# A change to a kernel

A Trainium2 kernel in raw Bass. Each change is traced through the code before it is run; then its result is given, and at the end why.

## The inputs

From the reference program:

~~~python
kernel_name = 'mk_vit_tower_d1_tok_img768_r4_b7b4ca'
~~~

The reference program's inputs, by name, type and shape:

~~~text
x: float32 [16, 3, 96, 96]
L0_tok_W: float32 [192, 768]
L0_tok_b: float32 [192]
L0_attn_w_in: float32 [192, 768]
L0_attn_b_in: float32 [768]
L0_attn_w_filt: float32 [64, 192]
L0_attn_b_filt: float32 [192]
L0_attn_w_short: float32 [192, 1, 3]
L0_attn_b_short: float32 [192]
L0_attn_w_out: float32 [192, 192]
L0_attn_b_out: float32 [192]
L0_ffn_router_w: float32 [192, 8]
L0_ffn_router_b: float32 [8]
L0_ffn_w1: float32 [8, 192, 288]
L0_ffn_b1: float32 [8, 288]
L0_ffn_w2: float32 [8, 288, 192]
L0_ffn_b2: float32 [8, 192]
~~~

## The kernel

This version passes the check below. Parts that the changes do not touch are left out, as marked.

~~~python
import math
import concourse.bass as bass
from concourse import mybir
from contextlib import ExitStack
D = 192
DA, DB = 128, 64
IMAGES, SEQ = 16, 36
TOK = IMAGES * SEQ
TT = [(s, min(128, TOK - s)) for s in range(0, TOK, 128)]
NT = len(TT)
PIX = 768
KP = PIX // 128
PAIRS = IMAGES // 2
PTOK = 2 * SEQ
POINTS = 54
PF = 2 * POINTS
HALF = TOK // 2
HIM = IMAGES // 2
TAPS = 64
E = 8
HID = 288
HC = E * HID // 128
UNITS = HC // 2
REST = 6
NARROW = 2 * UNITS - 4
EXPERT = [u - (u > REST) for u in range(UNITS)]
GATE_COL = [(192, 128), (320, 128), (448, 128), (576, 128), (704, 64)]
P_BZA, P_BZB, P_BV1A, P_BV2A, P_BV2B, P_WSA, P_WSB, P_BSA, P_BSB, P_B1 = 0, 1, 2, 3, 4, 5, 8, 11, 12, 13
NPAR = P_B1 + HC
GATE_LOW = 32
GROWS = GATE_LOW + 2 * E
CHUNKS = [(0, 1), (2, 3, 4)]
EPS = 1e-5
W2_STEPS = {1: 3, 5: 4, 9: 5}
LOW_STEPS = {1: 0, 2: 1, 14: 4, 16: 5}
LN2_STEPS = {4: 2, 5: 3, 6: 4}
NORM_LAG = 4
ROUTE_STEP = 16
GATE_STEPS = {8: 0, 26: 1}
MERGE_STEP = 4
PIECES = 6
W1P = HC * 128 // PIECES
W2P = HC // PIECES
WARM = 8
BROW = 96
XROWS = BROW + 1
ROOTED = 3
FIRST = (0, 3, KP)
GE_RING, RING = 5, 6
TR2_BANK = (4, 2, 4, 5, 4)
MERGE_BANK = (2, 3, 2, 3, 4)
TR2_LAG = 7
HIGH_LAG, DOWN_LAG, TAKE_LAG = 2, 5, 4
# ... lines 54 to 57 left out
def columns(pack):
    at, found = 0, {}
    for name, width in pack.items():
        found[name] = slice(at, at + width)
        at += width
    return found
def build(nc, xt, tokw, win, binx, rows128, rows65, rows108, late128, b2, w1, w2, c_sel, out):
    f32, f32r, u32 = mybir.dt.float32, mybir.dt.float32r, mybir.dt.uint32
    ALU, ACT, AX = mybir.AluOpType, mybir.ActivationFunctionType, mybir.AxisListType
    ctx = ExitStack()
    with ctx:
        def sb(name, shape, dt=f32):
            return ctx.enter_context(nc.sbuf_tensor(name, shape, dt))
        def sem(name):
            return ctx.enter_context(nc.semaphore(name))
# ... lines 73 to 82 left out
        at = columns(ROWS128)
        ident_s, par_s, iota_s, rb_s = (pk128[:, at[n]] for n in ("ident", "par", "iota", "rb"))
        rw_s = pk128[:, at["rw"]].rearrange("p (a e) -> p a e", a=2)
        at = columns(ROWS65)
        waug_s = pk65[:, at["waug"]]
        basis_s = pk65[:, at["basis"]].rearrange("p (a r) -> p a r", a=2)
        at = columns(ROWS108)
        fwd_s = pk108[:XROWS, at["fwd"]]
        inv_s = pk108[:, at["inv"]].rearrange("p (a t) -> p a t", a=2)
        at = columns(LATE128)
        woa_s, wob_s = pkl[:, at["wo_a"]], pkl[:, at["wo_b"]]
        rw_hl = sb("rw_hl", [128, 2, 2, E], f32r)
        stage = sb("stage", [128, PIECES, 2 * W1P])
        w1_h = sb("w1_h", [128, 2, HC * 128], f32r)
        w1_l = sb("w1_l", [128, HC * 128], f32r)
        stage2 = sb("stage2", [128, PIECES, W2P * D])
        w2_hl = sb("w2_hl", [128, HC, 2, D], f32r)
        b2_s = sb("b2_s", [GROWS, D])
        b2_hl = sb("b2_hl", [128, D], f32r)
        sel_r = sb("sel_r", [128, 2 * 128], f32r)
        eps_s = sb("eps_s", [128, 1])
        scrap = sb("scrap", [128, 4])
        minus_half = sb("minus_half", [128, 1])
        euler = sb("euler", [128, E * len(CHUNKS[-1])])
        idle = sb("idle", [128, 512], mybir.dt.bfloat16)
        h_s = sb("h_s", [128, NT, D])
        h2_both = sb("h2_both", [128, 2, NT, D])
        h2_s = h2_both[:, 0]
        st = [sb(f"st{n}", [128, NT, 6]) for n in range(2)]
        mv = [sb(f"mv{n}", [128, NT, 2]) for n in range(2)]
        sd = [sb(f"sd{n}", [128, NT]) for n in range(2)]
        rs = [sb(f"rs{n}", [128, NT]) for n in range(2)]
        nb = sb("nb", [128, NT])
        xn = sb("xn", [128, NT, 2 * DA])
        xt32 = sb("xt32", [128, 2, TOK])
        xth = sb("xth", [128, 2, TOK], f32r)
        xtl = sb("xtl", [128, 2, TOK], f32r)
        spec_s = sb("spec_s", [PF, 2, D])
        xp_h = sb("xp_h", [128, 2, 2, D], f32r)
        xp_l = sb("xp_l", [128, 2, 2, D], f32r)
        fwd_h = sb("fwd_h", [XROWS, PF], f32r)
        fwd_l = sb("fwd_l", [XROWS, PF], f32r)
        p_s = [x_s[:PF, n * PAIRS * D:(n + 1) * PAIRS * D].rearrange("p (g d) -> p g d", d=D) for n in range(2)]
        zs_a = sb("zs_a", [DA, 2, HALF])
        zs_b = sb("zs_b", [128, 2, HALF])
        u_a = g_a = zs_a
        u_b = sb("u_b", [DB, 2, HALF])
# ... lines 130 to 143 left out
        dl = sb("dl", [128, NT, E])
        ex = sb("ex", [128, NT, E])
        m1 = sb("m1", [128, NT, E])
        m2 = sb("m2", [128, NT, E])
        mk = sb("mk", [128, NT, E])
        em = sb("em", [128, NT, E])
        se = sb("se", [128, NT])
        re = sb("re", [128, NT])
        gt = sb("gt", [128, NT, E])
        ghl = sb("ghl", [128, NT, 2 * GATE_LOW])
        gT = sb("gT", [128, NT * 128], f32r)
        CW = max(sum(TT[t][1] for t in ts) for ts in CHUNKS)
        ge = x_s[:, :GE_RING * CW].rearrange("p (r c) -> p r c", c=CW)
        gm = x_s[:, GE_RING * CW:(GE_RING + 2) * CW].rearrange("p (r c) -> p r c", c=CW)
        gmhl = sb("gmhl", [128, RING, 2 * CW], f32r)
        bank = [ctx.enter_context(nc.psum_tensor(f"bank{i}", [128, 512], f32)) for i in range(8)]
        ld_win, ld_128, ld_65, ld_108, ld_late, ld_b2, ld_binx, ld_sel, stored = map(
            sem, ["ld_win", "ld_128", "ld_65", "ld_108", "ld_late", "ld_b2", "ld_binx", "ld_sel", "stored"])
        ld_w1, ld_w2 = ([sem(f"ld_{n}_{q}") for q in range(PIECES)] for n in ("w1", "w2"))
        ld_x0, ld_tokw = ([sem(f"ld_{n}_{k}") for k in range(len(FIRST) - 1)] for n in ("x0", "tokw"))
        ld_x = [sem(f"ld_x{t}") for t in range(NT)]
        tok_done, spec_mm, tr_done, px_done, fwd_done, gate_mm, wo_done = map(
            sem, ["tok_done", "spec_mm", "tr_done", "px_done", "fwd_done", "gate_mm", "wo_done"])
        xp_blank, bias_hi, bias_lo, px_lo, fwd_hi, fwd_lo = map(
            sem, ["xp_blank", "bias_hi", "bias_lo", "px_lo", "fwd_hi", "fwd_lo"])
        tr2_done, rt_done, gtr_done, up_done, gb_done, down_done, unit_done = map(
            sem, ["tr2_done", "rt_done", "gtr_done", "up_done", "gb_done", "down_done", "unit_done"])
        w1_first, win_hi, w1_hi, w2_hi, sm_hi, win_lo, sm_lo = map(
            sem, ["w1_first", "win_hi", "w1_hi", "w2_hi", "sm_hi", "win_lo", "sm_lo"])
        w1_lo, w2_lo = ([sem(f"{n}_lo_{q}") for q in range(PIECES)] for n in ("w1", "w2"))
        idle_set, powers_set, no_gates_set = sem("idle_set"), sem("powers_set"), sem("no_gates_set")
        b2_blank, sel_blank, ghl_blank, second_blank, folded = map(
            sem, ["b2_blank", "sel_blank", "ghl_blank", "second_blank", "folded"])
        eps_set, lg_set, spec_ev, h_ready, h2_ready, ones_set = map(
            sem, ["eps_set", "lg_set", "spec_ev", "h_ready", "h2_ready", "ones_set"])
        xt_ready, nb_ready = sem("xt_ready"), sem("nb_ready")
        eps_added = [sem(f"eps_added{k}") for k in (1, 2)]
        stat, var_ready, sd_ready, rs_ready, xn_ready, hi_ready, split = (
            [sem(f"{n}{k}") for k in (1, 2)] for n in
            ("stat", "var_ready", "sd_ready", "rs_ready", "xn_ready", "hi_ready", "split"))
        px_ev, spec_mul, silu_done, gate_done, xs_mid, xs_step, yt_done = map(
            sem, ["px_ev", "spec_mul", "silu_done", "gate_done", "xs_mid", "xs_step", "yt_done"])
        inv_done, y_done = ([sem(f"{n}_{k}") for k in "ab"] for n in ("inv_done", "y_done"))
        lg_ev = [sem("lg_ev_0"), sem("lg_ev_1")]
        taken, half_taken = sem("taken"), sem("half_taken")
        mx_ready, dl_ready, ix_ready, best, exp_done, sum_ready, ghl_ready, gT_ready = map(
            sem, ["mx_ready", "dl_ready", "ix_ready", "best", "exp_done", "sum_ready", "ghl_ready", "gT_ready"])
        gelu_done, gm_done, gmh_done, gml_done, gml_pool = map(
            sem, ["gelu_done", "gm_done", "gmh_done", "gml_done", "gml_pool"])
        steps = [(c, j) for c in range(len(CHUNKS)) for j in range(HC)]
        NS = len(steps)
        def rest_of(i):
            c, j = steps[i]
            return 2 * c + j % 2 if j // 2 == REST else None
        def taken_by(u):
            return sum(len(CHUNKS[v // UNITS]) for v in range(u + 1))
        def tile_order(c):
            return CHUNKS[c][-1:] + CHUNKS[c][:-1] if c else CHUNKS[c]
        def by_act(c, k):
            return c == len(CHUNKS) - 1 and k == 1
        def unit_bank(u, t):
            if stacks(t):
                return bank[4 + u % 2], 0
            if u >= UNITS:
                return bank[2 * (u % 2) + t - CHUNKS[-1][0]], 0
            return bank[u % 2], (t - CHUNKS[u // UNITS][0]) * D
        def low_made(i):
            if HC <= i < 2 * NARROW:
                return gml_pool, i - HC + 1
            return gml_done, i + 1 if i < HC else i + 1 - (2 * NARROW - HC)
        def wide(u, t):
            return UNITS <= u < NARROW and not stacks(t)
        def spread_bank(r, w):
            return bank[2 + r][:, :w] if r < 2 else bank[5 - r % 2][:, D:D + w]
        def gates_bank(c, w):
            return bank[5][:GROWS, D:D + w] if c else bank[3][:GROWS, :w]
        def stacked(u, t):
            return stacks(t) and u < 2 * UNITS - 1
        def chunk_cols(c):
            s = TT[CHUNKS[c][0]][0]
            return s, sum(TT[t][1] for t in CHUNKS[c])
        def piece1(q):
            return stage[:, q, :].rearrange("p (a n) -> p a n", a=2)
        def piece2(q):
            return stage2[:, q, :].rearrange("p (j d) -> p j d", d=D)
        def transposed(b, rows):
            return bank[b][:, :256].rearrange("p (a c) -> p a c", a=2)[:, :, :rows]
        def stacks(t):
            return 2 * TT[t][1] <= 128
        def high_cols(c, t):
            s, n = TT[t]
            at = s - chunk_cols(c)[0]
            return slice(at, at + n)
        def low_cols(c, t):
            w, last = chunk_cols(c)[1], CHUNKS[c][-1]
            if not stacks(last):
                shift = w
            elif t == last:
                shift = TT[last][1]
            else:
                shift = w + TT[last][1]
            at = high_cols(c, t)
            return slice(at.start + shift, at.stop + shift)
        def tile_of(token):
            return token // 128
        block = ctx.enter_context(nc.Block())
        @block.sync
        def _(sp):
            def load_x(t):
                s, n = TT[t]
                c = slice(KP * s, KP * (s + n))
                sp.dma_start(x_s[:, c], xt[:, c]).then_inc(ld_x[t], 16)
            for k in range(len(FIRST) - 1):
                c = slice(FIRST[k] * 128, FIRST[k + 1] * 128)
                sp.dma_start(x_s[:, c], xt[:, c]).then_inc(ld_x0[k], 16)
            load_x(1)
            load_x(2)
            load_x(3)
            sp.dma_start(win_s[:, :, :], win).then_inc(ld_win, 16)
            load_x(4)
            sp.dma_start(pk65[:, :], rows65).then_inc(ld_65, 16)
            sp.dma_start(pk108[:, :], rows108).then_inc(ld_108, 16)
            for q in range(2):
                sp.dma_start(stage[:, q, :], w1[:, q, :]).then_inc(ld_w1[q], 16)
            sp.dma_start(pkl[:, :], late128).then_inc(ld_late, 16)
            sp.dma_start(b2_s[:, :], b2).then_inc(ld_b2, 16)
            for q in range(2, PIECES):
                sp.dma_start(stage[:, q, :], w1[:, q, :]).then_inc(ld_w1[q], 16)
            for q in range(PIECES):
                sp.dma_start(stage2[:, q, :], w2[:, q, :]).then_inc(ld_w2[q], 16)
            for c in range(len(CHUNKS)):
                for k, t in enumerate(tile_order(c)):
                    if not by_act(c, k):
                        s, n = TT[t]
                        sp.wait_ge(taken, taken_by((c + 1) * UNITS - 2) + k + 1)
                        sp.dma_start(out[s:s + n, :], h2_s[:n, t, :]).then_inc(stored, 16)
            sp.wait_ge(stored, 16 * NT)
        @block.gpsimd
        def _(pool):
# ... lines 283 to 288 left out
            g.memset(xp_l[:].bitcast(f32), 0.0).then_inc(xp_blank, 1)
            g.memset(b2_hl[:, :].bitcast(f32), 0.0).then_inc(b2_blank, 1)
            g.memset(sel_r[:, :].bitcast(f32), 0.0).then_inc(sel_blank, 1)
            g.memset(gT[:, :].bitcast(f32), 0.0).then_inc(no_gates_set, 1)
            g.memset(ghl[:, :, :], 0.0).then_inc(ghl_blank, 1)
            g.memset(h2_both[:, 1], 0.0).then_inc(second_blank, 1)
            def low_w1(q):
                if q == 0:
                    pool.wait_ge(w1_first, 1)
                else:
                    pool.wait_ge(w1_hi, q)
                c = slice(q * W1P, (q + 1) * W1P)
                g.tensor_tensor(w1_l[:, c], piece1(q)[:, 0], w1_h[:, 0, c].bitcast(f32), ALU.subtract).then_inc(w1_lo[q], 1)
                pool.wait_ge(w1_lo[q], 1)
                g.tensor_tensor(w1_h[64:128, 1, c], piece1(q)[64:128, 1], w1_h[64:128, 1, c].bitcast(f32),
                                ALU.subtract).then_inc(w1_lo[q], 1)
                pool.wait_ge(w1_lo[q], 2)
            def low_w2(q):
                pool.wait_ge(w2_hi, q + 1)
                c = slice(q * W2P, (q + 1) * W2P)
                g.tensor_tensor(w2_hl[:, c, 1, :], piece2(q), w2_hl[:, c, 0, :].bitcast(f32), ALU.subtract).then_inc(w2_lo[q], 1)
            def small_lows():
                pool.wait_ge(sm_hi, 2)
                g.tensor_tensor(rw_hl[:, 0, 1, :], rw_s[:, 0], rw_hl[:, 0, 0, :].bitcast(f32), ALU.subtract).then_inc(sm_lo, 1)
                pool.wait_ge(sm_lo, 1)
                g.tensor_tensor(rw_hl[64:128, 1, 0, :], rw_s[64:128, 1], rw_hl[64:128, 1, 0, :].bitcast(f32),
                                ALU.subtract).then_inc(sm_lo, 1)
                pool.wait_ge(sm_lo, 2)
                g.tensor_tensor(b2_hl[GATE_LOW:GROWS, :], b2_s[GATE_LOW:GROWS, :], b2_hl[GATE_LOW:GROWS, :].bitcast(f32),
                                ALU.subtract).then_inc(sm_lo, 1)
                pool.wait_ge(sm_lo, 3)
            def inverse_deviation(n, t):
                rows = TT[t][1]
                pool.wait_ge(eps_added[n], t - ROOTED + 1 if n == 0 else t + 1)
                g.tensor_tensor(rs[n][:rows, t:t + 1], mv[n][:rows, t, 1:2], minus_half[:rows, :], ALU.pow).then_inc(rs_ready[n], 1)
                if n == 1:
                    pool.wait_ge(rs_ready[n], t + 1)
                    g.tensor_scalar(nb[:rows, t:t + 1], mv[n][:rows, t, 0:1], rs[n][:rows, t:t + 1], -1.0, ALU.mult,
                                    ALU.mult).then_inc(nb_ready, 1)
            def exponentials(c):
                ts = CHUNKS[c]
                w = slice(ts[0], ts[-1] + 1)
                pool.wait_ge(dl_ready, c + 1)
                powers_of = euler[:, :len(ts) * E].rearrange("p (t e) -> p t e", e=E)
                g.tensor_tensor(ex[:, w, :], powers_of, dl[:, w, :], ALU.pow).then_inc(exp_done, 1)
            def short(h):
                im = slice(h * HIM, (h + 1) * HIM)
                for tap in range(2):
                    for k, xs in enumerate((xs_a, xs_b)):
                        sv = xs[:, :].rearrange("p (b l) -> p b l", l=SEQ)[:, im, :]
                        ov = outer[h][k][tap].rearrange("p (b l) -> p b l", l=SEQ)
                        if tap == 0:
                            pool.wait_ge(xs_mid, 2 * h + k + 1)
                            dst, src = sv[:, :, 1:], ov[:, :, :-1]
                        else:
                            pool.wait_ge(xs_step, 4 * h + k + 1)
                            dst, src = sv[:, :, :-1], ov[:, :, 1:]
                        g.tensor_tensor(dst, dst, src, ALU.add).then_inc(xs_step, 1)
            pool.wait_ge(sel_blank, 1)
            pool.dma_start(sel_r[:2 * E, :], c_sel).then_inc(ld_sel, 16)
            pool.wait_ge(ld_binx, 16)
            pool.wait_ge(xp_blank, 2)
            pool.wait_ge(second_blank, 1)
            pool.wait_ge(bias_hi, 1)
            g.tensor_tensor(xp_l[BROW:XROWS].rearrange("p r q d -> p (r q) d"), bin_s[BROW:XROWS, None, :].broadcast_to([1, 4, D]),
                            xp_h[BROW:XROWS].rearrange("p r q d -> p (r q) d").bitcast(f32), ALU.subtract).then_inc(bias_lo, 1)
            pool.wait_ge(bias_lo, 1)
            pool.wait_ge(ld_w1[0], 16)
            pool.wait_ge(xn_ready[0], 6)
            g.tensor_copy(w1_h[:, :, :W1P], piece1(0)).then_inc(w1_first, 1)
            pool.wait_ge(powers_set, 1)
            inverse_deviation(0, 3)
            pool.wait_ge(fwd_hi, 1)
            g.tensor_tensor(fwd_l[:, :], fwd_s, fwd_h[:, :].bitcast(f32), ALU.subtract).then_inc(fwd_lo, 1)
            inverse_deviation(0, 4)
            pool.wait_ge(xn_ready[0], 2 * NT)
            low_w1(0)
            short(0)
# ... lines 367 to 381 left out
            def low(i):
                c = steps[i][0]
                ts = CHUNKS[c]
                pool.wait_ge(gmh_done, i + 1)
                r = rest_of(i)
                whole = ge[:, i % GE_RING] if r is None else gm[:, r % 2]
                for run in (ts[:-1], ts[-1:]):
                    src = slice(high_cols(c, run[0]).start, high_cols(c, run[-1]).stop)
                    dst = slice(low_cols(c, run[0]).start, low_cols(c, run[-1]).stop)
                    last = g.tensor_tensor(gmhl[:, i % RING, dst], whole[:, src],
                                           gmhl[:, i % RING, src].bitcast(f32), ALU.subtract)
                last.then_inc(gml_pool, 1)
            for i in range(HC, 2 * NARROW):
                low(i)
        @block.scalar
        def _(act):
            for k in range(len(FIRST) - 1):
                c = slice(FIRST[k], FIRST[k + 1] + (FIRST[k + 1] == KP))
                act.dma_start(tokw_s[:, c, :], tokw[:, c, :]).then_inc(ld_tokw[k], 16)
            act.dma_start(bin_s[BROW:XROWS, :], binx).then_inc(ld_binx, 16)
            act.dma_start(pk128[:, :], rows128).then_inc(ld_128, 16)
            def cut_high(dst, src, done):
                nc.scalar.activation(dst, src, ACT.Copy).then_inc(done, 1)
            def deviation(t):
                rows = TT[t][1]
                act.wait_ge(var_ready[0], t + 1)
                nc.scalar.activation(sd[0][:rows, t:t + 1], mv[0][:rows, t, 1:2], ACT.Sqrt,
                                     bias=eps_s[:rows, :]).then_inc(sd_ready[0], 1)
            def high_w1(q):
                act.wait_ge(ld_w1[q], 16)
                cut_high(w1_h[:, :, q * W1P:(q + 1) * W1P], piece1(q), w1_hi)
            def high_w2(q):
                act.wait_ge(ld_w2[q], 16)
                cut_high(w2_hl[:, q * W2P:(q + 1) * W2P, 0, :], piece2(q), w2_hi)
            def cut_tile(n, t, done, b):
                s, rows = TT[t]
                act.wait_ge(done, t + 1)
                nc.scalar.activation(xth[:, :, s:s + rows], transposed(b, rows), ACT.Copy).then_inc(hi_ready[n], 1)
            def keep(t, b):
                s, rows = TT[t]
                nc.scalar.activation(xt32[:, :, s:s + rows], transposed(b, rows), ACT.Copy).then_inc(xt_ready, 1)
            tables = [ACT.Sqrt, ACT.Silu, ACT.Gelu]
            def load_table(function):
                nc.scalar.activation(scrap[:, tables.index(function)][:, None], eps_s[:, :], function)
            def filter_spectrum():
                act.wait_ge(spec_mm, 1)
                nc.scalar.activation(spec_s[:, :, :], bank[5][:PF, :2 * D].rearrange("p (a d) -> p a d", a=2),
                                     ACT.Copy).then_inc(spec_ev, 1)
            act.wait_ge(eps_set, 1)
            load_table(ACT.Sqrt)
            act.wait_ge(ld_binx, 16)
            act.wait_ge(xp_blank, 1)
            cut_high(xp_h[BROW:XROWS].rearrange("p r q d -> p (r q) d"), bin_s[BROW:XROWS, None, :].broadcast_to([1, 4, D]), bias_hi)
            deviation(0)
            deviation(1)
            act.wait_ge(ld_win, 16)
            cut_high(win_h[:, 0, :], win_s[:, 0, :], win_hi)
            deviation(2)
# ... lines 440 to 447 left out
            def taps(h):
                act.wait_ge(xt_ready, (3, NT)[h])
                if h == 0:
                    act.wait_ge(tok_done, NT)
                c = slice(h * HALF, (h + 1) * HALF)
                for k, (xs, x, w, bias, rows) in enumerate(((xs_a, xt32[:, 0], P_WSA, P_BSA, DA),
                                                            (xs_b, xt32[:DB, 1], P_WSB, P_BSB, DB))):
                    nc.scalar.activation(xs[:, c], x[:, c], ACT.Identity, bias=par_s[:rows, bias:bias + 1],
                                         scale=par_s[:rows, w + 1:w + 2])
                    nc.scalar.activation(outer[h][k][0], x[:, c], ACT.Copy, scale=par_s[:rows, w:w + 1])
                    nc.scalar.activation(outer[h][k][1], x[:, c], ACT.Copy, scale=par_s[:rows, w + 2:w + 3]).then_inc(xs_mid, 1)
            def normalise(t):
                rows = TT[t][1]
                act.wait_ge(nb_ready, t + 1)
                nc.scalar.activation(xn[:rows, t, :DA], h2_s[:rows, t, :DA], ACT.Identity, bias=nb[:rows, t:t + 1],
                                     scale=rs[1][:rows, t:t + 1]).then_inc(xn_ready[1], 1)
                nc.scalar.activation(xn[:rows, t, DA:].rearrange("p (a d) -> p a d", a=2),
                                     h2_s[:rows, t:t + 1, DA:].broadcast_to([rows, 2, DB]), ACT.Identity,
                                     bias=nb[:rows, t:t + 1], scale=rs[1][:rows, t:t + 1]).then_inc(xn_ready[1], 1)
            def project(p):
                act.wait_ge(px_done, p + 1)
                if p >= 2:
                    act.wait_ge(fwd_done, p - 1)
                nc.scalar.activation(xp_h[:PTOK, p % 2], bank[4][:PTOK, :2 * D].rearrange("p (a d) -> p a d", a=2),
                                     ACT.Copy).then_inc(px_ev, 1)
            def silu_a(h):
                act.wait_ge(gate_mm, 5 * h + 1)
                nc.scalar.activation(zs_a[:, h, :], bank[6 + (5 * h) % 2][:, :HALF], ACT.Silu,
                                     bias=par_s[:, P_BZA:P_BZA + 1]).then_inc(silu_done, 1)
            def silu_b(h):
                act.wait_ge(gate_mm, 5 * h + 2)
                nc.scalar.activation(zs_b[64:128, h, :], bank[6 + (5 * h + 1) % 2][0:64, :HALF], ACT.Silu,
                                     bias=par_s[0:64, P_BZB:P_BZB + 1]).then_inc(silu_done, 1)
            filter_spectrum()
            act.wait_ge(ld_108, 16)
            cut_high(fwd_h[:, :], fwd_s, fwd_hi)
            project(0)
# ... lines 485 to 497 left out
            silu_b(1)
            project(3)
            act.wait_ge(ld_b2, 16)
            act.wait_ge(b2_blank, 1)
            cut_high(rw_hl[:, :, 0, :], rw_s, sm_hi)
            cut_high(b2_hl[:GROWS, :], b2_s[:, :], sm_hi)
            load_table(ACT.Gelu)
            high_w1(3)
            normalise(0)
            high_w1(4)
            normalise(1)
            cut_tile(1, 0, tr2_done, TR2_BANK[0])
            cut_tile(1, 1, tr2_done, TR2_BANK[1])
            high_w1(5)
            high_w2(0)
            high_w2(1)
            high_w2(2)
            def gelu(i):
                c, j = steps[i]
                w = chunk_cols(c)[1]
                act.wait_ge(up_done, i + 1)
                if i >= GE_RING:
                    act.wait_ge(*low_made(i - GE_RING))
                nc.scalar.activation(ge[:, i % GE_RING, :w], bank[6 + i % 2][:, :w], ACT.Gelu,
                                     bias=par_s[:, P_B1 + j:P_B1 + j + 1]).then_inc(gelu_done, 1)
            def high(i):
                w = chunk_cols(steps[i][0])[1]
                r = rest_of(i)
                if r is None:
                    act.wait_ge(gelu_done, i + 1)
                    src = ge[:, i % GE_RING, :w]
                else:
                    act.wait_ge(gm_done, r + 1)
                    src = gm[:, r % 2, :w]
                if i >= RING:
                    act.wait_ge(down_done, (i - RING) // 2 + 1)
                nc.scalar.activation(gmhl[:, i % RING, :w], src, ACT.Copy).then_inc(gmh_done, 1)
            for i in range(NS + HIGH_LAG):
                if i < NS:
                    gelu(i)
                if i >= HIGH_LAG:
                    high(i - HIGH_LAG)
                if i in W2_STEPS:
                    high_w2(W2_STEPS[i])
                if i - TR2_LAG in LN2_STEPS:
                    t = LN2_STEPS[i - TR2_LAG]
                    cut_tile(1, t, tr2_done, TR2_BANK[t])
                if i - NORM_LAG in LN2_STEPS:
                    normalise(LN2_STEPS[i - NORM_LAG])
            for c in range(len(CHUNKS)):
                for k, t in enumerate(tile_order(c)):
                    if by_act(c, k):
                        s, n = TT[t]
                        act.wait_ge(taken, taken_by((c + 1) * UNITS - 2) + k + 1)
                        act.dma_start(out[s:s + n, :], h2_s[:n, t, :]).then_inc(stored, 16)
        @block.vector
        def _(dve):
            v = nc.vector
            v.memset(idle[:, :], 0.0).then_inc(idle_set, 1)
            v.memset(y_b[DB:, :], 1.0).then_inc(ones_set, 1)
            def stats(n, tiles, src):
                for t in tiles:
                    rows = TT[t][1]
                    dve.wait_ge((h_ready, h2_ready)[n], t + 1)
                    v.bn_stats(st[n][:rows, t, :], src[:rows, t, :]).then_inc(stat[n], 1)
                for t in tiles:
                    rows = TT[t][1]
                    dve.wait_ge(stat[n], t + 1)
                    v.bn_aggr(mv[n][:rows, t, :], st[n][:rows, t, :]).then_inc(var_ready[n], 1)
                    if n == 1 or t >= ROOTED:
                        dve.wait_ge(var_ready[n], t + 1)
                        v.tensor_scalar(mv[n][:rows, t, 1:2], mv[n][:rows, t, 1:2], EPS, None, ALU.add).then_inc(eps_added[n], 1)
            def embed(t):
                rows = TT[t][1]
                dve.wait_ge(tok_done, t + 1)
                v.tensor_tensor(h_s[:rows, t, :], bank[t % 2][:rows, :D], tokb_s[:rows, :], ALU.add).then_inc(h_ready, 1)
                stats(0, (t,), h_s)
            def normalise(t):
                rows = TT[t][1]
                if t < ROOTED:
                    dve.wait_ge(sd_ready[0], t + 1)
                    v.reciprocal(rs[0][:rows, t:t + 1], sd[0][:rows, t:t + 1]).then_inc(rs_ready[0], 1)
                dve.wait_ge(rs_ready[0], t + 1)
                v.tensor_scalar(xn[:rows, t, :DA], h_s[:rows, t, :DA], mv[0][:rows, t, 0:1], rs[0][:rows, t:t + 1],
                                ALU.subtract, ALU.mult).then_inc(xn_ready[0], 1)
                v.tensor_scalar(xn[:rows, t, DA:].rearrange("p (a d) -> p a d", a=2),
                                h_s[:rows, t:t + 1, DA:].broadcast_to([rows, 2, DB]), mv[0][:rows, t, 0:1],
                                rs[0][:rows, t:t + 1], ALU.subtract, ALU.mult).then_inc(xn_ready[0], 1)
            def cut(n, t):
                s, rows = TT[t]
                c = slice(s, s + rows)
                dve.wait_ge(hi_ready[n], t + 1)
                if n == 0:
                    dve.wait_ge(xt_ready, t + 1)
                    src = xt32[:, :, c]
                else:
                    src = transposed(TR2_BANK[t], rows)
                v.tensor_tensor(xtl[:, :, c], src, xth[:, :, c].bitcast(f32), ALU.subtract).then_inc(split[n], 1)
            def low_w2(q):
                dve.wait_ge(w2_hi, q + 1)
                c = slice(q * W2P, (q + 1) * W2P)
                v.tensor_tensor(w2_hl[:, c, 1, :], piece2(q), w2_hl[:, c, 0, :].bitcast(f32), ALU.subtract).then_inc(w2_lo[q], 1)
            def low_w1(q):
                dve.wait_ge(w1_hi, q)
                c = slice(q * W1P, (q + 1) * W1P)
                v.tensor_tensor(w1_l[:, c], piece1(q)[:, 0], w1_h[:, 0, c].bitcast(f32), ALU.subtract).then_inc(w1_lo[q], 1)
                v.tensor_tensor(w1_h[64:128, 1, c], piece1(q)[64:128, 1], w1_h[64:128, 1, c].bitcast(f32),
                                ALU.subtract).then_inc(w1_lo[q], 1)
            def low_win_a():
                dve.wait_ge(win_hi, 1)
                v.tensor_tensor(win_l[:, :], win_s[:, 0, :], win_h[:, 0, :].bitcast(f32), ALU.subtract).then_inc(win_lo, 1)
            def low_win_b():
                dve.wait_ge(win_hi, 2)
                v.tensor_tensor(win_h[64:128, 1, :], win_s[64:128, 1, :], win_h[64:128, 1, :].bitcast(f32),
                                ALU.subtract).then_inc(win_lo, 1)
            def low_project(p):
                dve.wait_ge(px_ev, p + 1)
                if p == 0:
                    dve.wait_ge(xp_blank, 2)
                if p >= 2:
                    dve.wait_ge(fwd_done, p - 1)
                v.tensor_tensor(xp_l[:PTOK, p % 2], bank[4][:PTOK, :2 * D].rearrange("p (a d) -> p a d", a=2),
                                xp_h[:PTOK, p % 2].bitcast(f32), ALU.subtract).then_inc(px_lo, 1)
            def spectrum(p, parts=(0, 1)):
                dve.wait_ge(fwd_done, p + 1)
                dve.wait_ge(spec_ev, 1)
                for k in parts:
                    v.tensor_tensor(p_s[k][:, 2 * p:2 * p + 2, :], bank[5][:PF, :2 * D].rearrange("p (a d) -> p a d", a=2),
                                    spec_s[:, k:k + 1, :].broadcast_to([PF, 2, D]), ALU.mult).then_inc(spec_mul, 1)
            def gate_bank(h, m):
                return bank[6 + (5 * h + m) % 2]
            def first_gate_b(h):
                dve.wait_ge(silu_done, 2 * h + 2)
                v.scalar_tensor_tensor(u_b[:, h, :], gate_bank(h, 1)[64:128, :HALF], par_s[64:128, P_BZB:P_BZB + 1],
                                       zs_b[64:128, h, :], ALU.add, ALU.mult).then_inc(gate_done, 1)
            def first_gate_a(h):
                dve.wait_ge(gate_mm, 5 * h + 3)
                v.scalar_tensor_tensor(u_a[:, h, :], gate_bank(h, 2)[:, :HALF], par_s[:, P_BV1A:P_BV1A + 1],
                                       zs_a[:, h, :], ALU.add, ALU.mult).then_inc(gate_done, 1)
            def second_gate_a(h):
                dve.wait_ge(gate_mm, 5 * h + 4)
                dve.wait_ge(gate_done, 4 * h + 2)
                v.scalar_tensor_tensor(g_a[:, h, :], gate_bank(h, 3)[:, :HALF], par_s[:, P_BV2A:P_BV2A + 1],
                                       u_a[:, h, :], ALU.add, ALU.mult).then_inc(gate_done, 1)
            def second_gate_b(h):
                dve.wait_ge(gate_mm, 5 * h + 5)
                v.scalar_tensor_tensor(g_b[:, h, :], gate_bank(h, 4)[0:DB, :HALF], par_s[0:DB, P_BV2B:P_BV2B + 1],
                                       u_b[:, h, :], ALU.add, ALU.mult).then_inc(gate_done, 1)
            def mix(h, k):
                c = slice(h * HALF, (h + 1) * HALF)
                y, g, r = ((y_a, g_a, DA), (y_b, g_b, DB))[k]
                dve.wait_ge(inv_done[k], h + 1)
                dve.wait_ge(gate_done, 4 * h + 3 + k)
                v.tensor_tensor(y[:r, c], bank[k][:r, :HALF], g[:, h, :], ALU.mult).then_inc(y_done[k], 1)
            def add_short(h, k):
                c = slice(h * HALF, (h + 1) * HALF)
                yt, y, xs, r = ((yt_a, y_a, xs_a, DA), (yt_b, y_b, xs_b, DB))[k]
                dve.wait_ge(y_done[k], h + 1)
                dve.wait_ge(xs_step, 4 * h + 3 + k)
                v.tensor_tensor(yt[:r, c], y[:r, c], xs[:, c], ALU.add).then_inc(yt_done, 1)
            def residual(t):
                rows = TT[t][1]
                dve.wait_ge(wo_done, t + 1)
                v.tensor_tensor(h2_s[:rows, t, :], bank[MERGE_BANK[t]][:rows, :D], h_s[:rows, t, :],
                                ALU.add).then_inc(h2_ready, 1)
            def logits(c):
                ts = CHUNKS[c]
                n, w = len(ts), slice(ts[0], ts[-1] + 1)
                dve.wait_ge(lg_set, 1)
                dve.wait_ge(rt_done, c + 1)
                dve.wait_ge(ld_128, 16)
                groups = ((128, ts),) if c == 0 else ((128, ts[:-1]), (TT[-1][1], ts[-1:]))
                for part in range(2):
                    for k, (rows, tiles) in enumerate(groups):
                        g, m = slice(tiles[0], tiles[-1] + 1), len(tiles)
                        src = bank[5][:rows, :2 * E * NT].rearrange("p (t a e) -> p t a e", a=2, e=E)[:, g, part]
                        other = lg[:rows, g, :] if part else rb_s[:rows, None, :].broadcast_to([rows, m, E])
                        if part:
                            dve.wait_ge(lg_ev[c], k + 1)
                        v.tensor_tensor(lg[:rows, g, :], src, other, ALU.add).then_inc(lg_ev[c], 1)
                dve.wait_ge(lg_ev[c], 2 * len(groups))
                for t in ts:
                    v.max(mx[:, t, :], lg[:, t, :]).then_inc(mx_ready, 1)
                dve.wait_ge(mx_ready, ts[-1] + 1)
                v.tensor_tensor(dl[:, w, :], lg[:, w, :], mx[:, w, 0:1].broadcast_to([128, n, E]), ALU.subtract).then_inc(dl_ready, 1)
                for t in ts:
                    last = v.max_index(ix[:, t, :], mx[:, t, :], lg[:, t, :])
                last.then_inc(ix_ready, 1)
                dve.wait_ge(ix_ready, 2 * c + 1)
                v.tensor_copy(ixf[:, w, :], ix[:, w, 0:2]).then_inc(ix_ready, 1)
                dve.wait_ge(ix_ready, 2 * c + 2)
                iota = iota_s[:, None, :].broadcast_to([128, n, E])
                v.tensor_tensor(m1[:, w, :], iota, ixf[:, w, 0:1].broadcast_to([128, n, E]), ALU.is_equal).then_inc(best, 1)
                v.tensor_tensor(m2[:, w, :], iota, ixf[:, w, 1:2].broadcast_to([128, n, E]), ALU.is_equal).then_inc(best, 1)
                dve.wait_ge(best, 4 * c + 2)
                v.tensor_tensor(mk[:, w, :], m1[:, w, :], m2[:, w, :], ALU.add).then_inc(best, 1)
            def gate_values(c):
# ... lines 695 to 712 left out
                v.tensor_tensor(pairs[:, :, :, E:2 * E], gt[:, w, None, :].broadcast_to([128, n, 2, E]),
                                pairs[:, :, :, 0:E], ALU.subtract).then_inc(ghl_ready, 1)
            def gates_down(c):
                s, cols = chunk_cols(c)
                dve.wait_ge(no_gates_set, 1)
                dve.wait_ge(gtr_done, c + 1)
                v.tensor_copy(gT[:GROWS, s:s + cols], gates_bank(c, cols)).then_inc(gT_ready, 1)
            def weigh(i):
                r, w = rest_of(i), chunk_cols(steps[i][0])[1]
                dve.wait_ge(gelu_done, i + 1)
                dve.wait_ge(gb_done, r + 1)
                v.tensor_tensor(gm[:, r % 2, :w], spread_bank(r, w), ge[:, i % GE_RING, :w], ALU.mult).then_inc(gm_done, 1)
            def low(i):
                c = steps[i][0]
                ts = CHUNKS[c]
                dve.wait_ge(gmh_done, i + 1)
                r = rest_of(i)
                whole = ge[:, i % GE_RING] if r is None else gm[:, r % 2]
                for run in ((ts[:-1], ts[-1:]) if stacks(ts[-1]) else (ts,)):
                    src = slice(high_cols(c, run[0]).start, high_cols(c, run[-1]).stop)
                    dst = slice(low_cols(c, run[0]).start, low_cols(c, run[-1]).stop)
                    last = v.tensor_tensor(gmhl[:, i % RING, dst], whole[:, src],
                                           gmhl[:, i % RING, src].bitcast(f32), ALU.subtract)
                last.then_inc(gml_done, 1)
            def take_tile(u, t, part):
                n = TT[t][1]
                b, at = unit_bank(u, t)
                src, acc = b[part * n:(part + 1) * n, at:at + D], h2_s[:n, t, :]
                if wide(u, t):
                    src, acc = b[:n, :2 * D].rearrange("p (a d) -> p a d", a=2), h2_both[:n, :, t, :]
                if u % UNITS == REST:
                    return v.tensor_tensor(acc, src, acc, ALU.add)
                e = EXPERT[u % UNITS]
                return v.scalar_tensor_tensor(acc, src, gt[:n, t, e:e + 1], acc, ALU.mult, ALU.add)
            def take(u):
# ... lines 748 to 758 left out
                for k, t in enumerate(order):
                    alone = unit_bank(u, order[-1])[0] is not unit_bank(u, t)[0]
                    if alone:
                        dve.wait_ge(unit_done, sum(len(CHUNKS[v // UNITS]) - 1 for v in range(u)) + k + 1)
                    else:
                        dve.wait_ge(down_done, u + 1)
# ... lines 765 to 847 left out
        def _(pe):
            mm = nc.tensor.matmul
            def five(dst, rows, cols, n, w_h, w_l, x_side, start=True, stop=True):
                terms = ((xth[:, 0], w_h[:, 0]), (xth[:, 0], w_l), (xtl[:, 0], w_h[:, 0]),
                         (xth[:, 1], w_h[:, 1]), (xtl[:, 1], w_h[:, 1]))
                for k, (x, w) in enumerate(terms):
                    a, b = x[:, rows], w[:, cols]
                    if x_side == "moving":
                        a, b = b, a
                    last = mm(dst, a, b, start=start and k == 0, stop=stop and k == len(terms) - 1)
                return last
            pe.wait_ge(idle_set, 1)
            for _ in range(WARM):
                mm(bank[7][:, :], idle[:, :128], idle[:, :], start=True, stop=True)
            def filter_spectrum():
                pe.wait_ge(ld_65, 16)
                for k in range(2):
                    last = mm(bank[5][:PF, k * D:(k + 1) * D], basis_s[:, k, :], waug_s, start=True, stop=True)
                last.then_inc(spec_mm, 1)
            def embed(t):
                s, n = TT[t]
                if t > 0:
                    pe.wait_ge(ld_x[t], 16)
                if t >= 2:
                    pe.wait_ge(h_ready, t - 1)
                for k in range(KP):
                    if t == 0 and k in FIRST:
                        pe.wait_ge(ld_x0[FIRST.index(k)], 16)
                        pe.wait_ge(ld_tokw[FIRST.index(k)], 16)
                    last = mm(bank[t % 2][:n, :D], x_s[:, KP * s + k * n:KP * s + (k + 1) * n], tokw_s[:, k, :],
                              start=k == 0, stop=k == KP - 1)
                last.then_inc(tok_done, 1)
            def transpose(n, t, b, done):
                rows = TT[t][1]
                pe.wait_ge(xn_ready[n], 2 * t + 2)
                if n == 0 and t >= 2:
                    pe.wait_ge(xt_ready, t - 1)
                if n == 1 and t == 0:
                    pe.wait_ge(px_lo, 4)
# ... lines 887 to 893 left out
                nc.tensor.transpose(dst[:, 0], xn[:rows, t, 0:DA], ident_s[:rows, :rows])
                nc.tensor.transpose(dst[:, 1], xn[:rows, t, DA:], ident_s[:rows, :rows]).then_inc(done, 1)
            def project(p):
                pe.wait_ge(split[0], tile_of((2 * p + 2) * PTOK - 1) + 1)
                if p == 0:
                    pe.wait_ge(win_lo, 2)
                else:
                    pe.wait_ge(px_lo, p)
                for q in range(2):
                    g = 2 * p + q
                    last = five(bank[4][:PTOK, q * D:(q + 1) * D], slice(g * PTOK, (g + 1) * PTOK), slice(0, D), 0,
                                win_h, win_l, "stationary")
                last.then_inc(px_done, 1)
            def forward(p):
                if p == 0:
                    pe.wait_ge(bias_lo, 1)
                    pe.wait_ge(fwd_lo, 1)
                    pe.wait_ge(spec_ev, 1)
                else:
                    pe.wait_ge(spec_mul, 2 * p)
                pe.wait_ge(px_lo, p + 1)
                high, low = (x[:XROWS, p % 2] for x in (xp_h, xp_l))
                mm(bank[5][:PF, :2 * D], fwd_h[:, :], high, start=True, stop=False)
                mm(bank[5][:PF, :2 * D], fwd_l[:, :], high, start=False, stop=False)
                mm(bank[5][:PF, :2 * D], fwd_h[:, :], low, start=False, stop=True).then_inc(fwd_done, 1)
            def gate(h, m):
                i = 5 * h + m
# ... lines 921 to 933 left out
            def inverse(h, k, pairs=range(PAIRS // 2)):
# ... lines 935 to 944 left out
                if g == PAIRS // 2 - 1:
                    last.then_inc(inv_done[k], 1)
            def merge(t):
                s, n = TT[t]
                pe.wait_ge(yt_done, 2 * ((s + n - 1) // HALF + 1))
                if t == 2:
                    pe.wait_ge(split[1], 2)
                if t < 2:
                    pe.wait_ge(xt_ready, NT)
                    pe.wait_ge(ld_late, 16)
                    pe.wait_ge(ones_set, 1)
                elif t < 4:
                    pe.wait_ge(h2_ready, t - 1)
                b = bank[MERGE_BANK[t]][:n, :D]
                mm(b, yt_a[:, s:s + n], woa_s, start=True, stop=False)
                mm(b, yt_b[:, s:s + n], wob_s, start=False, stop=True).then_inc(wo_done, 1)
            def logits(c):
                if c == 0:
                    pe.wait_ge(sm_lo, 3)
                    pe.wait_ge(spec_mul, 8)
                pe.wait_ge(split[1], CHUNKS[c][-1] + 1)
                for t in CHUNKS[c]:
                    s, n = TT[t]
                    dst = bank[5][:n, 2 * t * E:2 * (t + 1) * E]
                    mm(dst, xth[:, 0, s:s + n], rw_hl[:, 0, :, :], start=True, stop=False)
                    mm(dst[:, :E], xtl[:, 0, s:s + n], rw_hl[:, 0, 0, :], start=False, stop=False)
                    mm(dst[:, :E], xth[:, 1, s:s + n], rw_hl[:, 1, 0, :], start=False, stop=False)
                    last = mm(dst[:, :E], xtl[:, 1, s:s + n], rw_hl[:, 1, 0, :], start=False, stop=True)
                last.then_inc(rt_done, 1)
            def gates_across(c):
                pe.wait_ge(ghl_ready, 3 * c + 3)
                if c == 0:
                    pe.wait_ge(h2_ready, NT)
                else:
                    pe.wait_ge(taken, taken_by(UNITS))
                s0, cols = chunk_cols(c)
                for t in CHUNKS[c]:
                    s, n = TT[t]
                    last = nc.tensor.transpose(gates_bank(c, cols)[:, s - s0:s - s0 + n], ghl[:n, t, :GROWS], ident_s[:n, :n])
                last.then_inc(gtr_done, 1)
            def up(i):
                c, j = steps[i]
                s, w = chunk_cols(c)
                if i == 0:
                    pe.wait_ge(gate_done, 8)
                if i >= 2:
                    pe.wait_ge(gelu_done, i - 1)
                if c == 0 and j % 3 == 0:
                    pe.wait_ge(w1_lo[j // 3], 2)
                five(bank[6 + i % 2][:, :w], slice(s, s + w), slice(j * 128, (j + 1) * 128), 1, w1_h, w1_l,
                     "moving").then_inc(up_done, 1)
            def spread(i):
                r, c = rest_of(i), steps[i][0]
                s, w = chunk_cols(c)
                if r == 0:
                    pe.wait_ge(ld_sel, 16)
                if r >= 2:
                    pe.wait_ge(taken, taken_by(i // 2 - 4 + r % 2))
                pe.wait_ge(gT_ready, c + 1)
                q = r % 2
                mm(spread_bank(r, w), sel_r[:, q * 128:(q + 1) * 128], gT[:, s:s + w], start=True,
                   stop=True).then_inc(gb_done, 1)
            def down(u):
                c, k = u // UNITS, u % UNITS
# ... lines 1009 to 1027 left out
                for t in tile_order(c):
# ... lines 1029 to 1054 left out
                    if t != tile_order(c)[-1]:
                        last.then_inc(unit_done, 1)
                last.then_inc(down_done, 1)
            embed(0)
            embed(1)
# ... lines 1060 to 1117 left out
def hidden_order():
    import numpy as np
    units = np.arange(E * HID).reshape(E, HID)
    whole = HID // 128 * 128
    return np.concatenate([units[:REST, :whole].reshape(-1), units[:, whole:].reshape(-1), units[REST:, :whole].reshape(-1)])
def constants():
# ... lines 1124 to 1141 left out
        rows, cols = slice(b * SEQ, (b + 1) * SEQ), slice(b * POINTS, (b + 1) * POINTS)
# ... lines 1143 to 1148 left out
    sel = np.tile((np.arange(E)[:, None] == expert[None, :]), (2, 1))
    made = dict(basis=basis.reshape(TAPS + 1, -1), fwd=fwd, inv=inv.reshape(PF, -1), ident=np.eye(128),
                iota=np.tile(np.arange(E), (128, 1)), sel=sel)
    return {n: np.ascontiguousarray(a, dtype=np.float32) for n, a in made.items()}
def kernel(x, L0_tok_W, L0_tok_b, L0_attn_w_in, L0_attn_b_in, L0_attn_w_filt, L0_attn_b_filt,
# ... lines 1154 to 1158 left out
    def split_rows(w, twice):
        return w[:DA], np.concatenate([w[DA:], w[DA:]]) if twice else w[DA:]
# ... lines 1161 to 1185 left out
    def pack(rows, layout, **parts):
        assert {n: p.shape[1] for n, p in parts.items()} == layout, (rows, layout)
        return np.concatenate([np.pad(p, ((0, rows - len(p)), (0, 0))) for p in parts.values()], 1)
    def all_rows(row):
        return np.tile(row, (128, 1))
# ... lines 1191 to 1204 left out
    args = [nc.dram_tensor(k, v.shape, mybir.dt.from_np(v.dtype), kind="ExternalInput").ap() for k, v in arrays.items()]
    out = nc.dram_tensor("out", (TOK, D), mybir.dt.float32, kind="ExternalOutput").ap()
# ... lines 1207 to 1210 left out
~~~

## The check

Each version is built for the chip and then run in the instruction-level simulator with its race detector on. The run must end, and the outputs must be finite and agree with the reference within bounds. A version can fail by a data race, a semaphore race, a deadlock, NaN or inf, wrong values, a read of memory that it has not written, or a refusal by the build. The simulator fills memory that was never written with NaN and refuses most reads of bytes that still belong to an earlier tile.

## Change 1, to the kernel above

~~~diff
--- before.py
+++ after.py
@@ -104,7 +104,6 @@
         scrap = sb("scrap", [128, 4])
         minus_half = sb("minus_half", [128, 1])
         euler = sb("euler", [128, E * len(CHUNKS[-1])])
-        idle = sb("idle", [128, 512], mybir.dt.bfloat16)
         h_s = sb("h_s", [128, NT, D])
         h2_both = sb("h2_both", [128, 2, NT, D])
         h2_s = h2_both[:, 0]
@@ -114,6 +113,7 @@
         rs = [sb(f"rs{n}", [128, NT]) for n in range(2)]
         nb = sb("nb", [128, NT])
         xn = sb("xn", [128, NT, 2 * DA])
+        idle = xn[:, 0, :].bitcast(mybir.dt.bfloat16)
         xt32 = sb("xt32", [128, 2, TOK])
         xth = sb("xth", [128, 2, TOK], f32r)
         xtl = sb("xtl", [128, 2, TOK], f32r)
@@ -153,6 +153,7 @@
         ghl = sb("ghl", [128, NT, 2 * GATE_LOW])
         gT = sb("gT", [128, NT * 128], f32r)
         CW = max(sum(TT[t][1] for t in ts) for ts in CHUNKS)
+        upper = sb("upper", [128, CW], f32r)
         ge = x_s[:, :GE_RING * CW].rearrange("p (r c) -> p r c", c=CW)
         gm = x_s[:, GE_RING * CW:(GE_RING + 2) * CW].rearrange("p (r c) -> p r c", c=CW)
         gmhl = sb("gmhl", [128, RING, 2 * CW], f32r)
@@ -176,7 +177,7 @@
             sem, ["b2_blank", "sel_blank", "ghl_blank", "second_blank", "folded"])
         eps_set, lg_set, spec_ev, h_ready, h2_ready, ones_set = map(
             sem, ["eps_set", "lg_set", "spec_ev", "h_ready", "h2_ready", "ones_set"])
-        xt_ready, nb_ready = sem("xt_ready"), sem("nb_ready")
+        xt_ready, nb_ready, upper_hi, upper_lo = map(sem, ["xt_ready", "nb_ready", "upper_hi", "upper_lo"])
         eps_added = [sem(f"eps_added{k}") for k in (1, 2)]
         stat, var_ready, sd_ready, rs_ready, xn_ready, hi_ready, split = (
             [sem(f"{n}{k}") for k in (1, 2)] for n in
@@ -244,6 +245,10 @@
                 shift = w + TT[last][1]
             at = high_cols(c, t)
             return slice(at.start + shift, at.stop + shift)
+        def upper_cols(t):
+            c = next(c for c, ts in enumerate(CHUNKS) if t in ts)
+            at = TT[t][0] - chunk_cols(c)[0]
+            return slice(at, at + TT[t][1])
         def tile_of(token):
             return token // 128
         block = ctx.enter_context(nc.Block())
@@ -309,14 +314,11 @@
                 g.tensor_tensor(w2_hl[:, c, 1, :], piece2(q), w2_hl[:, c, 0, :].bitcast(f32), ALU.subtract).then_inc(w2_lo[q], 1)
             def small_lows():
                 pool.wait_ge(sm_hi, 2)
-                g.tensor_tensor(rw_hl[:, 0, 1, :], rw_s[:, 0], rw_hl[:, 0, 0, :].bitcast(f32), ALU.subtract).then_inc(sm_lo, 1)
+                g.tensor_tensor(rw_hl[:, :, 1, :], rw_s, rw_hl[:, :, 0, :].bitcast(f32), ALU.subtract).then_inc(sm_lo, 1)
                 pool.wait_ge(sm_lo, 1)
-                g.tensor_tensor(rw_hl[64:128, 1, 0, :], rw_s[64:128, 1], rw_hl[64:128, 1, 0, :].bitcast(f32),
+                g.tensor_tensor(b2_hl[GATE_LOW:GROWS, :], b2_s[GATE_LOW:GROWS, :], b2_hl[GATE_LOW:GROWS, :].bitcast(f32),
                                 ALU.subtract).then_inc(sm_lo, 1)
                 pool.wait_ge(sm_lo, 2)
-                g.tensor_tensor(b2_hl[GATE_LOW:GROWS, :], b2_s[GATE_LOW:GROWS, :], b2_hl[GATE_LOW:GROWS, :].bitcast(f32),
-                                ALU.subtract).then_inc(sm_lo, 1)
-                pool.wait_ge(sm_lo, 3)
             def inverse_deviation(n, t):
                 rows = TT[t][1]
                 pool.wait_ge(eps_added[n], t - ROOTED + 1 if n == 0 else t + 1)
@@ -417,6 +419,11 @@
                 s, rows = TT[t]
                 act.wait_ge(done, t + 1)
                 nc.scalar.activation(xth[:, :, s:s + rows], transposed(b, rows), ACT.Copy).then_inc(hi_ready[n], 1)
+            def cut_upper(t):
+                n = TT[t][1]
+                if t == CHUNKS[1][0]:
+                    act.wait_ge(rt_done, 1)
+                nc.scalar.activation(upper[:64, upper_cols(t)], transposed(TR2_BANK[t], n)[:64, 1], ACT.Copy).then_inc(upper_hi, 1)
             def keep(t, b):
                 s, rows = TT[t]
                 nc.scalar.activation(xt32[:, :, s:s + rows], transposed(b, rows), ACT.Copy).then_inc(xt_ready, 1)
@@ -507,7 +514,9 @@
             high_w1(4)
             normalise(1)
             cut_tile(1, 0, tr2_done, TR2_BANK[0])
+            cut_upper(0)
             cut_tile(1, 1, tr2_done, TR2_BANK[1])
+            cut_upper(1)
             high_w1(5)
             high_w2(0)
             high_w2(1)
@@ -542,6 +551,7 @@
                 if i - TR2_LAG in LN2_STEPS:
                     t = LN2_STEPS[i - TR2_LAG]
                     cut_tile(1, t, tr2_done, TR2_BANK[t])
+                    cut_upper(t)
                 if i - NORM_LAG in LN2_STEPS:
                     normalise(LN2_STEPS[i - NORM_LAG])
             for c in range(len(CHUNKS)):
@@ -553,7 +563,7 @@
         @block.vector
         def _(dve):
             v = nc.vector
-            v.memset(idle[:, :], 0.0).then_inc(idle_set, 1)
+            v.memset(idle, 0.0).then_inc(idle_set, 1)
             v.memset(y_b[DB:, :], 1.0).then_inc(ones_set, 1)
             def stats(n, tiles, src):
                 for t in tiles:
@@ -593,6 +603,11 @@
                 else:
                     src = transposed(TR2_BANK[t], rows)
                 v.tensor_tensor(xtl[:, :, c], src, xth[:, :, c].bitcast(f32), ALU.subtract).then_inc(split[n], 1)
+                if n == 1:
+                    if t == CHUNKS[1][0]:
+                        dve.wait_ge(rt_done, 1)
+                    v.tensor_tensor(upper[64:, upper_cols(t)], src[64:, 1], xth[64:, 1, c].bitcast(f32),
+                                    ALU.subtract).then_inc(upper_lo, 1)
             def low_w2(q):
                 dve.wait_ge(w2_hi, q + 1)
                 c = slice(q * W2P, (q + 1) * W2P)
@@ -858,7 +873,7 @@
                 return last
             pe.wait_ge(idle_set, 1)
             for _ in range(WARM):
-                mm(bank[7][:, :], idle[:, :128], idle[:, :], start=True, stop=True)
+                mm(bank[7][:, :], idle[:, :128], idle, start=True, stop=True)
             def filter_spectrum():
                 pe.wait_ge(ld_65, 16)
                 for k in range(2):
@@ -960,16 +975,17 @@
                 mm(b, yt_b[:, s:s + n], wob_s, start=False, stop=True).then_inc(wo_done, 1)
             def logits(c):
                 if c == 0:
-                    pe.wait_ge(sm_lo, 3)
+                    pe.wait_ge(sm_lo, 2)
                     pe.wait_ge(spec_mul, 8)
                 pe.wait_ge(split[1], CHUNKS[c][-1] + 1)
+                pe.wait_ge(upper_hi, CHUNKS[c][-1] + 1)
+                pe.wait_ge(upper_lo, CHUNKS[c][-1] + 1)
                 for t in CHUNKS[c]:
                     s, n = TT[t]
                     dst = bank[5][:n, 2 * t * E:2 * (t + 1) * E]
                     mm(dst, xth[:, 0, s:s + n], rw_hl[:, 0, :, :], start=True, stop=False)
                     mm(dst[:, :E], xtl[:, 0, s:s + n], rw_hl[:, 0, 0, :], start=False, stop=False)
-                    mm(dst[:, :E], xth[:, 1, s:s + n], rw_hl[:, 1, 0, :], start=False, stop=False)
-                    last = mm(dst[:, :E], xtl[:, 1, s:s + n], rw_hl[:, 1, 0, :], start=False, stop=True)
+                    last = mm(dst, upper[:, upper_cols(t)], rw_hl[:, 1, :, :], start=False, stop=True)
                 last.then_inc(rt_done, 1)
             def gates_across(c):
                 pe.wait_ge(ghl_ready, 3 * c + 3)
~~~

### Trace

1. The hunks in order.
- `idle` stops being its own tensor and becomes `xn[:, 0, :].bitcast(bfloat16)`.
- `upper` is a new SBUF tensor, [128, CW] f32r; CW = 320.
- Semaphores `upper_hi` and `upper_lo` are added.
- `upper_cols(t)` gives columns inside the chunk of tile t.
- `small_lows` writes `rw_hl[:, :, 1, :]` in one op; `sm_lo` now ends at 2.
- ACT gains `cut_upper(t)`, which reads PSUM bank `TR2_BANK[t]`, rows 0–63, and is called after each `cut_tile(1, t, ...)`.
- DVE `memset` and PE warm matmuls use the new `idle`.
- DVE `cut(1, t)` gains a second op reading the same bank, rows 64–127.
- PE `logits` waits for `sm_lo` 2, `upper_hi` and `upper_lo`, and issues three matmuls per tile.

2. `idle` in `xn`. `xn[:, 0, :]` is 256 fp32 = 512 bf16, the old shape. The zeros are read by eight warm matmuls, and `normalise(0)` on DVE later overwrites them. Could that overtake the matmuls? It follows `sd_ready[0]`, from `var_ready[0]`, from `h_ready`, from `tok_done` 1, which `embed(0)` raises on PE after the warm-up. The Trainium skill (TensorE) says matmuls start and complete in program order. Closed by `dve.wait_ge(tok_done, t + 1)`.

3. Columns of `upper`. Tiles 0, 1 take 0:128 and 128:256; tiles 2, 3, 4 take 0:128, 128:256, 256:320. That fits 320. Tile 2 overwrites tile 0's columns, and both writers wait for `rt_done` 1, raised by the last matmul of `logits(0)`. Tiles 3 and 4 follow on the same queues. Closed by `act.wait_ge(rt_done, 1)` and its DVE twin. Growth is 1280 − 1024 = 256 bytes per partition.

4. The arithmetic. The second half of `xn` is the 64 features twice, so rows 0–63 and 64–127 of the transposed half agree. `upper` holds the high part over the low part. `rw_hl[:, 1, 0]` stays high on all 128 rows and `rw_hl[:, 1, 1]` becomes the low part. The old lower-half subtraction used `rw_s[64:128, 1]` with its own high part, consistent with duplicated weight rows, though the packing in `kernel` is partly left out. The new product gives (xh + xl)·wh in columns 0–7 and (xh + xl)·wl in 8–15; `logits` on DVE adds both parts. The same four products are formed, closed by `src = ...[:, g, part]`.

5. Accumulation and operands. The first matmul starts all 16 columns, the second adds to 8, the third adds to 16 and stops. The moving operand is 2×8 = 16 columns. `upper` is written as f32r on all 128 rows, 64 by ACT and 64 by DVE. The DVE op has one PSUM and one SBUF input, both at partition 64. The Pool op touches SBUF only and runs after `sm_hi` 2. These are legal.

6. Counts. `upper_hi` and `upper_lo` each have one producer and reach 5. `logits(0)` asks for 2, `logits(1)` for 5. `sm_lo` reaches 2. Could `cut_upper(2)` deadlock on `rt_done`? It runs at ACT trip 11, whereas `logits(0)` needs tiles 0 and 1 only, cut before `gelu(0)`. `up(0)` reads `xtl` without a `split` wait of its own, so an earlier PE instruction likely waited for `split[1]` 2. That fits `logits(0)` standing before it; the PE main order is left out. No cycle shows.

7. Bank reads. `cut_tile(1, t)` reads bank `TR2_BANK[t]` and raises `hi_ready[1]`. Before the change, that was ACT's last read of the tile, and DVE read the bank only after it. Now ACT goes straight on to `transposed(TR2_BANK[t], n)[:64, 1]`, while DVE, released by the same `hi_ready[1]`, reads `src = transposed(TR2_BANK[t], rows)` over all 128 rows. Does anything order the two? DVE waits for `hi_ready[1]`, not `upper_hi`; ACT waits for no `split`. For tile 0 both read bank 4, quadrants 0 and 1. The Trainium skill (PSUM) says two engines on one bank × quadrant at once collide, ScalarE read with VectorE read included, and that readers then mostly get wrong data. That is an unordered bank conflict on every one of the five tiles.

8. Later writers of those banks. `split[1]` is raised by DVE's first op, but DVE now reads the bank once more, and so does ACT. `merge(2)` writes bank 2, columns 0–191, after `pe.wait_ge(split[1], 2)`. The reads of tile 1 cover columns 128–255, so 128–191 overlap. `split[1]` 2 alone proves neither extra read done. If `logits(0)` stands earlier on PE, its `upper_hi` 2 and `upper_lo` 2 cover both; if not, this races unless another wait covers both reads. The deciding order is left out.

9. Tile 4 reuses bank 4 after tile 2. `transpose(1, 4, ...)` waits for `xn_ready[1]` 10, which comes from `normalise(4)` at ACT trip 10. `cut_upper(2)` comes at trip 11, so that wait does not cover it. `up(13)` waits for `gelu_done` 12, i.e. `gelu(11)`, also before `cut_upper(2)`. Only from `up(14)`, which needs `gelu(12)`, is it covered. The other waits in `transpose` are left out; one on `split[1]` 3 would cover neither ACT's nor DVE's additional read. The place stays exposed on the printed lines.

10. Banks with a good closing. Tile 2 follows tile 0 in bank 4: its `xn_ready[1]` 6 comes from `normalise(2)` at ACT trip 8, after `cut_upper(0)` on a FIFO engine. Tile 3's bank 5 is rewritten by `logits(1)`, which waits for both new counts at 5.

11. Weighing. The arithmetic, aliases, counts and column reuse hold. First stands the ACT/DVE overlap on bank 4 at tile 0, unordered by any printed wait; then the reuse of bank 4 by tile 4, where `split[1]` no longer means that all reads are over. Doubt remains because the hidden waits may cover the reuse and the detector may not count two reads. A data race on a PSUM bank is the likelier outcome.

Verdict before the run: it fails with a data race (chance of passing: 36 in 100).

### Result

The version failed with a data race.

~~~text
PsumBankConflict: PSUM bank conflict (core 0): DVE READ(bank4) and the earlier Activation READ(bank4) both use PSUM bank 4, partitions 0-31, and nothing orders them: the earlier instruction is Activation instruction #57 and engine DVE is only synchronized with Activation instructions through #56.
Prior Instruction I-314 : ACT Activation out=[dt.float32r@upper_set:[[320, 64], [1, 128]]] in=[dt.float32@bank4_set+128:[[512, 64], [1, 128]], 0, 1, 0] func=ActivationFunctionType.Copy  update:S[upper_hi]++1
Current Instruction I-709 : DVE TensorTensor wait:S[hi_ready2]>=1 out=[dt.float32r@xtl_set:[[1152, 128], [576, 2], [1, 128]]] in=[dt.float32@bank4_set:[[512, 128], [1, 256]], dt.float32@xth_set:[[1152, 128], [576, 2], [1, 128]]] op=AluOpType.subtract  update:S[split2]++1
~~~

## Trying a fix

Step 7 found this fault: I-314, Activation #57, is `cut_upper(0)` on bank 4; I-709 waits only for `hi_ready2` 1, raised by #56. Repair: place both added reads ahead of the operations raising `hi_ready[1]` and `split[1]`, also closing steps 8 and 9.

~~~diff
--- before.py
+++ after.py
@@ -422,4 +422,5 @@
             def cut_upper(t):
                 n = TT[t][1]
+                act.wait_ge(tr2_done, t + 1)
                 if t == CHUNKS[1][0]:
                     act.wait_ge(rt_done, 1)
@@ -514,8 +515,8 @@
             high_w1(4)
             normalise(1)
+            cut_upper(0)
             cut_tile(1, 0, tr2_done, TR2_BANK[0])
-            cut_upper(0)
+            cut_upper(1)
             cut_tile(1, 1, tr2_done, TR2_BANK[1])
-            cut_upper(1)
             high_w1(5)
             high_w2(0)
@@ -551,6 +552,6 @@
                 if i - TR2_LAG in LN2_STEPS:
                     t = LN2_STEPS[i - TR2_LAG]
+                    cut_upper(t)
                     cut_tile(1, t, tr2_done, TR2_BANK[t])
-                    cut_upper(t)
                 if i - NORM_LAG in LN2_STEPS:
                     normalise(LN2_STEPS[i - NORM_LAG])
@@ -603,5 +604,4 @@
                 else:
                     src = transposed(TR2_BANK[t], rows)
-                v.tensor_tensor(xtl[:, :, c], src, xth[:, :, c].bitcast(f32), ALU.subtract).then_inc(split[n], 1)
                 if n == 1:
                     if t == CHUNKS[1][0]:
@@ -609,4 +609,5 @@
                     v.tensor_tensor(upper[64:, upper_cols(t)], src[64:, 1], xth[64:, 1, c].bitcast(f32),
                                     ALU.subtract).then_inc(upper_lo, 1)
+                v.tensor_tensor(xtl[:, :, c], src, xth[:, :, c].bitcast(f32), ALU.subtract).then_inc(split[n], 1)
             def low_w2(q):
                 dve.wait_ge(w2_hi, q + 1)
~~~

ACT finishes both bank reads before `hi_ready[1]` releases DVE, and `split[1]` now follows every read, so any wait on it covers bank reuse. Counts and space stay the same. The new risk is at tile 2: both signals now come after `rt_done` 1, which would deadlock if PE waited for tile 2 ahead of `logits(0)`. That order is left out, but the chunk order makes `logits(0)` likely first. A pass is likely. Chance of passing: 87 in 100.

The patched version passed the check.

The run confirms the new order and shows no deadlock at tile 2, which rested on PE's left-out order; the patched version was not run on a chip. The patch cures the fault and keeps the whole change. It moves the waits for `rt_done` 1 ahead of tile 2's `xth` and `xtl` cuts, which need nothing from `logits(0)`. The DVE swap was not tested alone, so the run does not prove it necessary.

## Why change 1 failed

The deciding rule is in the message and in the Trainium skill's PSUM page: two engines on one bank × quadrant must be ordered, reads included. Before the change, `hi_ready[1]` came from ACT's last read of each tile's bank, so DVE's wait for it was enough.

A chip is exposed too: the page measured ScalarE-read against VectorE-read collisions raising `PSUM_COLLISION` and mostly wrong data when accesses overlap. This kernel on a chip: not run.

The trace in hindsight. The forecast before the first run was right, and step 7 decided it. The run settles step 11's doubt: the detector does count two reads.

Step 7's "on every one of the five tiles" stands on the printed lines, though the message shows it only for tile 0. For tile 2, `dve.wait_ge(rt_done, 1)` precedes only the second DVE op, so it does not order the first op.

Steps 8 and 9 rested on left-out lines (PE's order, waits in `transpose`). The suspected later overwrites stay unsettled for the failing version. In the patched version a wait on `split[1]` covers both extra reads: DVE's comes before the op that raises it, and ACT's comes before the `hi_ready[1]` that this op waited for. Whether every later writer has such a wait rests on left-out lines; the check found no conflict.

To carry over. When a second read of a PSUM bank is added after the instruction whose semaphore hands that bank to another engine, check that the new read and the other engine's accesses to the same quadrants of that bank are ordered, one way or the other, even if both only read.
